# A change to a kernel

A Trainium2 kernel in Tile. Each change is traced through the code before it is run; then its result is given, and at the end why.

## The inputs

From the reference program:

~~~python
kernel_name = 'mk_decoder_preln_d1_seqx_r4_682b52'
~~~

The reference program's inputs, by name, type and shape:

~~~text
x: float32 [8, 512, 256]
ctx_1024: float32 [8, 64, 256]
mask_BxSxS2_if1: int32 [8, 512, 64]
L0_attn_w_qkv: float32 [768, 256]
L0_attn_w_out: float32 [256, 256]
L0_xattn_Wq: float32 [256, 256]
L0_xattn_bq: float32 [256]
L0_xattn_Wk: float32 [256, 256]
L0_xattn_bk: float32 [256]
L0_xattn_Wv: float32 [256, 256]
L0_xattn_bv: float32 [256]
L0_xattn_Wo: float32 [256, 256]
L0_xattn_bo: float32 [256]
L0_ffn_Wqkv: float32 [768, 256]
L0_ffn_bqkv: float32 [768]
L0_ffn_Wo: float32 [256, 256]
L0_ffn_bo: float32 [256]
L0_ffn_g1: float32 [256]
L0_ffn_be1: float32 [256]
L0_ffn_g2: float32 [256]
L0_ffn_be2: float32 [256]
L0_ffn_Wg: float32 [8, 256]
L0_ffn_W1: float32 [8, 256, 1024]
L0_ffn_b1: float32 [8, 1024]
L0_ffn_W2: float32 [8, 1024, 256]
L0_ffn_b2: float32 [8, 256]
~~~

## The kernel

This version passes the check below.

~~~python
from contextlib import ExitStack, contextmanager
import concourse.bass as bass
import concourse.tile as tile
from concourse import mybir
from concourse._compat import with_exitstack
F32 = mybir.dt.float32
I32 = mybir.dt.int32
BF16 = mybir.dt.bfloat16
AF = mybir.ActivationFunctionType
ALU = mybir.AluOpType
AX = mybir.AxisListType
PSUM = bass.MemoryType.PSUM
B, S, D = 8, 512, 256
P = 128
NC = S // P
H, HD = 16, 16
NKC = 64
PRE = 16
FH, FHD = 4, 64
E, DF = 8, 1024
NFC = DF // P
GP = P // B
NG = 4
NBLK = S // (GP * NG)
EPS = 1e-5
NEG = -1e30
NGRP = S // GP
NT = (B * S + E * (P - 1)) // P
ROW = 2 * D + 1
FAR = 1 << 20
C_ID, C_CUR, C_TRI, C_BM, C_FM, C_REP, C_REV, C_MISC = (0, 128, 256, 512, 768, 896, 1024, 1032)
C_LT, C_TOK, C_POS, C_TILE, C_128, C_SCAN, C_E4 = (1036, 1164, 1196, 1236, 1276, 1308, 1372)
C_H32, C_OF32, C_SELX, C_QUAD = (1380, 1636, 1892, 2148)
C_N = 2152
@contextmanager
def in_order(tc):
    traced = tc.nc.cur_bb.bb.instructions
    before = len(traced)
    yield
    et = mybir.EngineType
    last = {et.PE: None, et.DVE: None, et.Activation: None, et.Pool: None}
    for i in list(traced)[before:]:
        if i.engine in last:
            if last[i.engine] is not None:
                tc.add_manual_dep(
                    i,
                    last[i.engine].name,
                    mybir.DependencyInfo(mybir.DependencyClass.NoSync, mybir.DependencyReason.DATA),
                    reason="in_order",
                )
            last[i.engine] = i
def in_steps(works):
    step = 0
    works = sorted(works, key=lambda w: w[0])
    active = []
    while works or active:
        while works and works[0][0] <= step:
            active.insert(0, works.pop(0)[1])
        for w in list(active):
            if next(w, StopIteration) is StopIteration:
                active.remove(w)
        step += 1
@with_exitstack
def decoder_kernel(ctx: ExitStack, tc: tile.TileContext, a: dict, out: bass.AP):
    nc = tc.nc
    dram = ctx.enter_context(tc.tile_pool(name="dram", bufs=1, space=bass.MemoryType.DRAM))
    const = ctx.enter_context(tc.tile_pool(name="const", bufs=1))
    small = ctx.enter_context(tc.tile_pool(name="small", bufs=4))
    x2d = dram.tile([B, S, D], F32, name="x2d")
    rows_d = dram.tile([E * B * S, ROW], I32, name="rows_d")
    cst = const.tile([P, C_N], F32, name="cst")
    nc.sync.dma_start(cst, a["consts"])
    ident = cst[:, C_ID : C_ID + P]
    blk = cst[:, C_BM : C_BM + P]
    mask_e = cst[:, C_MISC : C_MISC + 1]
    mask_o = cst[:, C_MISC + 1 : C_MISC + 2]
    upto_q = const.tile([P, P], I32, name="upto_q")
    nc.vector.tensor_copy(upto_q, cst[:, C_TRI : C_TRI + P])
    upto_k = cst[:, C_TRI + P : C_TRI + 2 * P]
    nhalf = const.tile([P, NG], F32, name="nhalf")
    nc.gpsimd.memset(nhalf, -0.5)
    def row_bcast(pool, name):
        t = pool.tile([P, D], F32, name="bc_" + name)
        nc.sync.dma_start(t, a[name].partition_broadcast(P))
        return t
    def col(pool, ap, n, name):
        t = pool.tile([P, n], F32, name="col_" + name)
        nc.sync.dma_start(t, ap.rearrange("(c p) -> p c", p=P), allow_slow_non_contiguous=True)
        return t
    def weights(pool, name):
        n = a[name].shape[1]
        t = pool.tile([P, 2, n], F32, name="w_" + name)
        nc.sync.dma_start(t, a[name].rearrange("(k p) o -> p k o", p=P))
        return t
    def layernorm(dst, src):
        st = small.tile([P, NG, 6], F32, tag="st")
        mv = small.tile([P, NG, 2], F32, tag="mv")
        rs = small.tile([P, NG], F32, tag="rs")
        for i in range(NG):
            nc.vector.bn_stats(st[:, i, :], src[:, i, :])
        for i in range(NG):
            nc.vector.bn_aggr(mv[:, i, :], st[:, i, :])
        nc.vector.tensor_scalar(rs, mv[:, :, 1], EPS, None, ALU.add)
        nc.gpsimd.tensor_tensor(rs, rs, nhalf, ALU.pow)
        for i in range(NG):
            nc.vector.tensor_scalar(
                dst[:, i, :], src[:, i, :], mv[:, i, 0:1], rs[:, i : i + 1], ALU.subtract, ALU.mult
            )
    def transposed(dst, src, pool):
        for hf in range(2):
            ps = pool.tile([P, NG, P], F32, tag="m")
            for i in range(NG):
                nc.tensor.transpose(ps[:, i, :], src[:, i, hf * P : (hf + 1) * P], ident)
            if hf == 0:
                nc.vector.tensor_copy(dst[:, hf, :], ps.rearrange("p i t -> p (i t)"))
            else:
                nc.scalar.copy(dst[:, hf, :], ps.rearrange("p i t -> p (i t)"))
    def project(ps, w, o0, xT):
        for k in range(2):
            nc.tensor.matmul(ps, w[:, k, o0 : o0 + P], xT[:, k, :], start=k == 0, stop=k == 1)
    def project_rows(ps, w, o0, xT, t0):
        for k in range(2):
            nc.tensor.matmul(
                ps, xT[:, k, t0 : t0 + P], w[:, k, o0 : o0 + D], start=k == 0, stop=k == 1
            )
    with ExitStack() as p1:
        ps_a = p1.enter_context(tc.tile_pool(name="ps_a", bufs=2, space=PSUM))
        ps_m = p1.enter_context(tc.tile_pool(name="ps_m", bufs=4, space=PSUM))
        wp = p1.enter_context(tc.tile_pool(name="wp1", bufs=1))
        act = p1.enter_context(tc.tile_pool(name="act", bufs=2))
        one = p1.enter_context(tc.tile_pool(name="one", bufs=1))
        sp = p1.enter_context(tc.tile_pool(name="sp", bufs=4))
        ptp = p1.enter_context(tc.tile_pool(name="ptp", bufs=2))
        tmp = p1.enter_context(tc.tile_pool(name="tmp", bufs=4))
        wqkv = weights(wp, "wqkv")
        wout = weights(wp, "wout")
        xwk = weights(wp, "xwk")
        xwv = weights(wp, "xwv")
        xwq = weights(wp, "xwq")
        xwo = weights(wp, "xwo")
        xbk = col(wp, a["xbk"], 2, "xbk")
        xbq = col(wp, a["xbq"], 2, "xbq")
        xbv = row_bcast(wp, "xbv")
        xbo = row_bcast(wp, "xbo")
        ident_b = wp.tile([P, P], BF16, name="ident_b")
        nc.vector.tensor_copy(ident_b, ident)
        twice_b = wp.tile([NKC, 2, NKC], BF16, name="twice_b")
        nc.vector.tensor_copy(
            twice_b, cst[:NKC, C_ID : C_ID + NKC].unsqueeze(1).to_broadcast([NKC, 2, NKC])
        )
        selx_b = wp.tile([P, 2, P], BF16, name="selx_b")
        nc.vector.tensor_copy(
            selx_b, cst[:, C_SELX : C_SELX + 2 * P].rearrange("p (f k) -> p f k", f=2)
        )
        nxs = []
        for i in range(2):
            nxs.append(wp.tile([P, 2, 4, 32], BF16, name=f"nx{i}"))
            nc.gpsimd.memset(nxs[i], 0.0)
        heads32 = cst[:, C_H32 : C_H32 + 8 * 32].rearrange("p (j h) -> p j h", j=8)
        of32 = cst[:, C_OF32 : C_OF32 + 2 * P].rearrange("p (f d) -> p f d", f=2)
        kc = wp.tile([P, 2, B, 2, NKC], F32, name="kc")
        vc = wp.tile([P, B, H // 2, 2 * HD], F32, name="vc")
        nc.gpsimd.memset(vc, 0.0)
        ctxT = one.tile([P, 2, B * NKC], F32, tag="xT", name="ctxT")
        nc.sync.dma_start(ctxT, a["ctxT"].rearrange("(k p) t -> p k t", p=P))
        for hf in range(2):
            ps = ps_m.tile([P, 512], F32, tag="m")
            project(ps, xwk, hf * P, ctxT)
            for r, mask in enumerate((mask_e, mask_o)):
                nc.vector.tensor_scalar(
                    kc[:, hf, :, r, :],
                    ps.rearrange("p (b k) -> p b k", k=NKC),
                    xbk[:, hf : hf + 1],
                    mask,
                    ALU.add,
                    ALU.mult,
                )
        for b in range(B):
            ps = ps_m.tile([P, 512], F32, tag="m")
            for r in range(2):
                for k in range(2):
                    nc.tensor.matmul(
                        ps[r * 64 : (r + 1) * 64, :D],
                        ctxT[:, k, b * NKC : (b + 1) * NKC],
                        xwv[:, k, :],
                        start=k == 0,
                        stop=k == 1,
                    )
            for r in range(2):
                rows = slice(r * 64, (r + 1) * 64)
                nc.vector.tensor_tensor(
                    vc[rows, b, :, r * HD : (r + 1) * HD],
                    ps[rows, :D].rearrange("p (j d) -> p j d", d=2 * HD)[:, :, r * HD : (r + 1) * HD],
                    xbv[rows].rearrange("p (j d) -> p j d", d=2 * HD)[:, :, r * HD : (r + 1) * HD],
                    ALU.add,
                )
        vzs = []
        for i in range(2):
            vzs.append(wp.tile([P, NC, 2, D], F32, name=f"vz{i}"))
            nc.gpsimd.memset(vzs[i], 0.0)
        rows = [slice(32 * j, 32 * j + 32) for j in range(4)]
        state = [{} for _ in range(B)]
        def self_projections(b):
            t = state[b]
            t["x"] = xb = act.tile([P, NC, D], F32, tag="xb", bufs=3, name=f"xb{b}")
            nc.sync.dma_start(xb, a["x"][b].rearrange("(c p) d -> p c d", p=P))
            yield
            xn = one.tile([P, NC, D], F32, tag="xn", name=f"xn{b}")
            layernorm(xn, xb)
            yield
            xT = one.tile([P, 2, S], F32, tag="xT", name=f"xT{b}")
            transposed(xT, xn, ps_m)
            yield
            t["q"] = qT = act.tile([P, 2, S], F32, tag="qT", name=f"qT{b}")
            for hf in range(2):
                ps = ps_m.tile([P, 512], F32, tag="m")
                project(ps, wqkv, hf * P, xT)
                nc.scalar.activation(qT[:, hf, :], ps, AF.Copy, scale=0.25)
            yield
            t["k"] = kz = act.tile([P, 2, 2, S], F32, tag="kz", name=f"kz{b}")
            for hf in range(2):
                ps = ps_m.tile([P, 512], F32, tag="m")
                project(ps, wqkv, D + hf * P, xT)
                nc.vector.tensor_scalar(kz[:, hf, 0, :], ps, mask_e, None, ALU.mult)
                nc.scalar.activation(kz[:, hf, 1, :], ps, AF.Copy, scale=mask_o)
            yield
            t["v"] = vz = vzs[b % 2]
            def of_heads(t, r):
                return t.rearrange("p c (j r d) -> p c j r d", r=2, d=HD)[:, :, :, r, :]
            for c2 in range(NC // 2):
                ps = ps_m.tile([P, 2, D], F32, tag="m")
                for i in range(2):
                    project_rows(ps[:, i, :], wqkv, 2 * D, xT, (2 * c2 + i) * P)
                vc2 = vz[:, 2 * c2 : 2 * c2 + 2]
                nc.vector.tensor_copy(of_heads(vc2[:, :, 0, :], 0), of_heads(ps, 0))
                nc.scalar.copy(of_heads(vc2[:, :, 1, :], 1), of_heads(ps, 1))
            yield
            t["dv"] = dz = act.tile([P, NC - 1, 2, D], F32, tag="dz", name=f"dz{b}")
            for c in range(1, NC):
                nc.gpsimd.tensor_tensor(dz[:, c - 1], vz[:, c], vz[:, c - 1], ALU.subtract)
            t["kg"] = kg = act.tile([P, 2, P], F32, tag="kg", name=f"kg{b}")
            t["vg"] = vg = act.tile([P, 2, P], F32, tag="vg", name=f"vg{b}")
            ps = ps_m.tile([P, 2, P], F32, tag="m")
            for hf in range(2):
                for r in range(2):
                    nc.tensor.matmul(
                        ps[:, hf, :],
                        cst[:PRE, C_REP : C_REP + P],
                        vz[:PRE, 0, r, hf * P : (hf + 1) * P],
                        start=r == 0,
                        stop=r == 1,
                    )
                nc.vector.tensor_tensor(
                    kg[:, hf, :].rearrange("p (j r k) -> p j r k", r=2, k=PRE),
                    kz[:, hf, :, :PRE].unsqueeze(1).to_broadcast([P, 4, 2, PRE]),
                    blk.rearrange("p (j r k) -> p j r k", r=2, k=PRE),
                    ALU.mult,
                )
            nc.vector.tensor_tensor(
                vg, ps, blk.unsqueeze(1).to_broadcast([P, 2, P]), ALU.mult
            )
            t["o"] = act.tile([P, 2, S], F32, tag="oT", name=f"oT{b}")
        def add_output(b, w, oT):
            xb = state[b]["x"]
            for c2 in range(NC // 2):
                ps = ps_m.tile([P, 2, D], F32, tag="m")
                for i in range(2):
                    project_rows(ps[:, i, :], w, 0, oT, (2 * c2 + i) * P)
                sl = xb[:, 2 * c2 : 2 * c2 + 2, :]
                nc.vector.tensor_tensor(sl, ps, sl, ALU.add)
        def self_output(b):
            add_output(b, wout, state[b]["o"])
            yield
        def self_heads(b, c, hf):
            t = state[b]
            qT, kz, vz, dz, kg, vg, oT = (t[k] for k in ("q", "k", "v", "dv", "kg", "vg", "o"))
            q0 = c * P
            nk = P if c == 0 else P + PRE
            s = sp.tile([P, 8, P + PRE], F32, tag="s")
            nw = 1 if c == 0 else 2
            ps = []
            for jj in range(2):
                tl = ps_a.tile([P, 2, 512], F32, tag="a", name=f"sc{jj}")
                ps.append(tl[:, :, : 2 * nw * P].rearrange("p j (r w k) -> p j r w k", r=2, w=nw))
            for j in range(4):
                nc.tensor.matmul(
                    ps[j // 2][:, j % 2].rearrange("p r w k -> p r (w k)"),
                    qT[rows[j], hf, q0 : q0 + P],
                    kz[rows[j], hf, :, q0 + P - nw * P : q0 + P],
                    start=True,
                    stop=True,
                )
            if c > 0:
                pq = ps_m.tile([P, 8, PRE], F32, tag="m", name="pq")
                nc.tensor.matmul(
                    pq.rearrange("p h k -> p (h k)"),
                    qT[:, hf, q0 : q0 + P],
                    kg[:, hf, :],
                    start=True,
                    stop=True,
                )
            for jj in range(2):
                s4 = s[:, 4 * jj : 4 * jj + 4, :P].rearrange("p (j r) k -> p j r k", r=2)
                if c == 0:
                    nc.vector.tensor_tensor(
                        s4,
                        ps[jj][:, :, :, 0, :],
                        cst[:, C_CUR : C_CUR + P].unsqueeze(1).unsqueeze(1).to_broadcast([P, 2, 2, P]),
                        ALU.add,
                    )
                else:
                    nc.scalar.copy(s4, ps[jj][:, :, :, 0, :])
                    nc.vector.copy_predicated(
                        s4,
                        upto_q.unsqueeze(1).unsqueeze(1).to_broadcast([P, 2, 2, P]),
                        ps[jj][:, :, :, 1, :],
                    )
            if c > 0:
                nc.scalar.copy(s[:, :, P:], pq)
            if c == 1:
                nc.gpsimd.tensor_tensor(
                    s[:PRE, :, :PRE],
                    s[:PRE, :, :PRE],
                    cst[:PRE, C_CUR : C_CUR + PRE].unsqueeze(1).to_broadcast([PRE, 8, PRE]),
                    ALU.add,
                )
            nm = tmp.tile([P, 8], F32, tag="nm")
            nc.vector.tensor_reduce(nm, s[:, :, :nk], AX.X, ALU.max, negate=True)
            yield
            sm = tmp.tile([P, 8], F32, tag="sm")
            for h in range(8):
                nc.scalar.activation(
                    s[:, h, :nk],
                    s[:, h, :nk],
                    AF.Exp,
                    bias=nm[:, h : h + 1],
                    accum_out=sm[:, h : h + 1],
                )
            yield
            if c:
                sg = tmp.tile([P, 8, PRE], F32, tag="sg")
                nc.gpsimd.tensor_copy(sg, s[:, :, P:])
            rc = tmp.tile([P, 8], F32, tag="rc")
            nc.vector.reciprocal(rc, sm)
            pT = ptp.tile([P, 8, P], F32, tag="pT")
            pc = ptp.tile([P, 8, P], F32, tag="pc", name="pc") if c else pT
            for jj in range(2):
                hs = slice(4 * jj, 4 * jj + 4)
                pt = ps_m.tile([P, 4, P], F32, tag="m", name="pt")
                for h in range(4):
                    nc.tensor.transpose(pt[:, h, :], s[:, 4 * jj + h, :P], ident)
                if jj == 0:
                    nc.vector.tensor_copy(pT[:, hs, :], pt)
                else:
                    nc.scalar.copy(pT[:, hs, :], pt)
                if c:
                    nc.gpsimd.tensor_tensor(
                        pc[:, hs, :],
                        pT[:, hs, :],
                        upto_k.unsqueeze(1).to_broadcast([P, 4, P]),
                        ALU.mult,
                    )
            rx = tmp.tile([P, 8, HD], F32, tag="rx")
            nc.gpsimd.tensor_copy(rx, rc.unsqueeze(2).to_broadcast([P, 8, HD]))
            if c:
                pg = ps_m.tile([P, P], F32, tag="m", name="pg")
                nc.tensor.transpose(pg, sg.rearrange("p h k -> p (h k)"), ident)
                pgT = tmp.tile([P, P], F32, tag="pgT")
                nc.vector.tensor_copy(pgT, pg)
            yield
            ar = ps_m.tile([P, 2, P], F32, tag="m", name="ar")
            av = ar[:, 0, :]
            if c:
                nc.tensor.matmul(av, vg[:, hf, :], pgT, start=True, stop=False, skip_group_check=True)
            terms = [(vz[:, c], pT)] if c == 0 else [(vz[:, c - 1], pT), (dz[:, c - 1], pc)]
            for i, (v, p) in enumerate(terms):
                for r in range(2):
                    for j in range(4):
                        cols = hf * P + 32 * j
                        nc.tensor.matmul(
                            av[rows[j], :],
                            v[:, r, cols : cols + 32],
                            p[:, 2 * j + r, :],
                            start=c == 0 and r == 0,
                            stop=i == len(terms) - 1 and r == 1,
                            skip_group_check=True,
                        )
            nc.tensor.matmul(
                ar[:, 1, :], rx.rearrange("p h d -> p (h d)"), ident, start=True, stop=True,
                skip_group_check=True,
            )
            rT = tmp.tile([P, P], F32, tag="rT")
            nc.scalar.copy(rT, ar[:, 1, :])
            yield
            nc.vector.tensor_tensor(oT[:, hf, q0 : q0 + P], av, rT, ALU.mult)
        def context_start(b):
            t = state[b]
            xb = t["x"]
            xn = one.tile([P, NC, D], F32, tag="xn", name=f"yn{b}")
            layernorm(xn, xb)
            yield
            xT = one.tile([P, 2, S], F32, tag="xT", name=f"yT{b}")
            transposed(xT, xn, ps_m)
            mi = one.tile([P, NC, NKC], I32, tag="mi", name=f"mi{b}")
            nc.sync.dma_start(mi, a["mask"][b].rearrange("(c p) k -> p c k", p=P))
            t["mq"] = mq = one.tile([P, NC, NKC], BF16, tag="mq", name=f"mq{b}")
            nc.gpsimd.tensor_scalar(mq, mi, 0.0, NEG, ALU.is_equal, ALU.mult)
            yield
            t["xq"] = qT = one.tile([P, 2, S], F32, tag="xqT", name=f"xqT{b}")
            for hf in range(2):
                ps = ps_m.tile([P, 512], F32, tag="m")
                project(ps, xwq, hf * P, xT)
                nc.vector.tensor_scalar(
                    qT[:, hf, :], ps, xbq[:, hf : hf + 1], 0.25, ALU.add, ALU.mult
                )
            t["mT"] = one.tile([P, S], BF16, tag="mT", name=f"mT{b}")
            mj = one.tile([NKC, S], I32, tag="mj", name=f"mj{b}")
            nc.sync.dma_start(mj, a["maskT"][b])
            t["mk"] = mk = one.tile([NKC, S], BF16, tag="mk", name=f"mk{b}")
            nc.gpsimd.tensor_scalar(mk, mj, 0.0, NEG, ALU.is_equal, ALU.mult)
            t["xp"] = {}
            yield
            nc.gpsimd.tensor_tensor(xb, xb, xbo.unsqueeze(1).to_broadcast([P, NC, D]), ALU.add)
        def context_maxima(b, cc):
            t = state[b]
            qT = t["xq"]
            ps = [ps_a.tile([P, 2, 2, 4, NKC], F32, tag="a", name=f"xq{jj}") for jj in range(2)]
            for i in range(2):
                for hf in range(2):
                    for j in range(4):
                        nc.tensor.matmul(
                            ps[j // 2][:, j % 2, i, 2 * hf : 2 * hf + 2, :],
                            qT[rows[j], hf, (2 * cc + i) * P : (2 * cc + i + 1) * P],
                            kc[rows[j], hf, b],
                            start=i == hf == 0,
                            stop=False,
                            skip_group_check=True,
                        )
            for j in range(4):
                for i in range(2):
                    nc.tensor.matmul(
                        ps[j // 2][:, j % 2, i],
                        ident_b,
                        t["mq"][:, 2 * cc + i, :].unsqueeze(1).to_broadcast([P, 4, NKC]),
                        start=False,
                        stop=i == 1,
                        skip_group_check=True,
                    )
            nm = tmp.tile([P, 4, 2, 4], F32, tag="xnm")
            for jj in range(2):
                nc.vector.tensor_reduce(
                    nm[:, 2 * jj : 2 * jj + 2], ps[jj], AX.X, ALU.max, negate=True
                )
            nx = nxs[cc]
            nmv = nm.rearrange("p j i x -> p i j x")
            nc.vector.tensor_copy(nx[:, :, :, 0:8:2], nmv)
            nc.vector.tensor_tensor(nx[:, :, :, 1:8:2], nmv, nx[:, :, :, 0:8:2], ALU.subtract)
            yield
            pm = ps_m.tile([P, 2, P], BF16, tag="m", name="pm")
            for i in range(2):
                nc.tensor.transpose(pm[:, i, :], nx[:, i].rearrange("p j x -> p (j x)"), ident_b)
            nc.scalar.copy(
                t["mT"][:, 2 * cc * P : 2 * (cc + 1) * P], pm.rearrange("p i q -> p (i q)")
            )
        def context_scores(b, hf):
            t = state[b]
            qT = t["xq"]
            ps = [ps_a.tile([P, 2, S], F32, tag="a", name=f"xk{jj}") for jj in range(2)]
            for j in range(4):
                nc.tensor.matmul(
                    ps[j // 2][:, j % 2],
                    kc[rows[j], hf, b].rearrange("p r k -> p (r k)"),
                    qT[rows[j], hf, :],
                    start=True,
                    stop=False,
                )
            for j in range(4):
                nc.tensor.matmul(
                    ps[j // 2][:, j % 2],
                    twice_b.rearrange("p r k -> p (r k)"),
                    t["mk"],
                    start=False,
                    stop=False,
                )
            for j in range(4):
                nc.tensor.matmul(
                    ps[j // 2][:, j % 2],
                    selx_b[rows[j], hf, :],
                    t["mT"][rows[j], :],
                    start=False,
                    stop=True,
                )
            for jj in range(2):
                p = ptp.tile([P, 2, S], F32, tag="xp", bufs=4, name="xp")
                nc.scalar.activation(p, ps[jj], AF.Exp)
                t["xp"][hf, jj] = p
            yield
        def context_end(b):
            t = state[b]
            oT = one.tile([P, 2, S], F32, tag="xoT", name=f"xoT{b}")
            den = ps_m.tile([P, P], F32, tag="m", name="den")
            for hf in range(2):
                av = ps_m.tile([P, S], F32, tag="m", name="xav")
                for j in range(4):
                    nc.tensor.matmul(
                        av[rows[j], :],
                        vc[:, b, 4 * hf + j, :],
                        t["xp"][hf, j // 2][:, j % 2, :],
                        start=True,
                        stop=True,
                        skip_group_check=True,
                    )
                nc.scalar.copy(oT[:, hf, :], av)
            for hf in range(2):
                for j in range(4):
                    for c in range(NC):
                        nc.tensor.matmul(
                            den[rows[c], :],
                            heads32[:, 4 * hf + j, :],
                            t["xp"][hf, j // 2][:, j % 2, c * P : (c + 1) * P],
                            start=hf == j == 0,
                            stop=hf == 1 and j == 3,
                            skip_group_check=True,
                        )
            rd = tmp.tile([P, P], F32, tag="rd", bufs=1)
            nc.vector.reciprocal(rd, den)
            rz = one.tile([P, NC, P], F32, tag="rz", name=f"rz{b}")
            nc.gpsimd.tensor_tensor(
                rz,
                rd.unsqueeze(1).to_broadcast([P, NC, P]),
                cst[:, C_QUAD : C_QUAD + NC].unsqueeze(2).to_broadcast([P, NC, P]),
                ALU.mult,
            )
            yield
            for hf in range(2):
                ps = ps_m.tile([P, S], F32, tag="m")
                nc.tensor.matmul(
                    ps, of32[:, hf, :], rz.rearrange("p c q -> p (c q)"), start=True, stop=True
                )
                nc.vector.tensor_tensor(oT[:, hf, :], ps, oT[:, hf, :], ALU.mult)
            yield
            add_output(b, xwo, oT)
            nc.sync.dma_start(x2d[b].rearrange("(c p) d -> p c d", p=P), t["x"])
        works = []
        for b in range(B):
            s0 = 12 * b + 8
            works.append((s0 - 8, self_projections(b)))
            for u, at in enumerate((0, 1, 2, 3, 4, 5, 6, 9)):
                works.append((s0 + at, self_heads(b, u // 2, u % 2)))
            works.append((s0 + 14, self_output(b)))
            works.append((s0 + 15, context_start(b)))
            works.append((s0 + 19, context_maxima(b, 0)))
            works.append((s0 + 20, context_maxima(b, 1)))
            works.append((s0 + 22, context_scores(b, 0)))
            works.append((s0 + 23, context_scores(b, 1)))
            works.append((s0 + 24, context_end(b)))
        with in_order(tc):
            in_steps(works)
    wp = ctx.enter_context(tc.tile_pool(name="wp2", bufs=1))
    g2, be2 = (row_bcast(wp, n) for n in ("g2", "be2"))
    w2 = wp.tile([P, E, NFC, D], F32, name="w2")
    ones = wp.tile([P, P], F32, name="ones")
    nc.gpsimd.memset(ones, 1.0)
    seen0 = wp.tile([P, E], F32, name="seen0")
    nc.gpsimd.memset(seen0, 0.0)
    def over_tiles(row):
        return row.unsqueeze(1).to_broadcast([P, NG, D])
    seens = [seen0]
    with ExitStack() as p2:
        ps_a = p2.enter_context(tc.tile_pool(name="ps_a2", bufs=2, space=PSUM))
        ps_m = p2.enter_context(tc.tile_pool(name="ps_m2", bufs=4, space=PSUM))
        wf = p2.enter_context(tc.tile_pool(name="wf", bufs=1))
        fx = p2.enter_context(tc.tile_pool(name="fx", bufs=2))
        fs = p2.enter_context(tc.tile_pool(name="fs", bufs=3))
        state = [{} for _ in range(NBLK)]
        def block_load(n):
            state[n]["x"] = x2 = fx.tile([P, NG, D], F32, tag="x2", bufs=3, name=f"x2_{n}")
            for g in range(NG):
                p0 = (n * NG + g) * GP
                nc.sync.dma_start(x2[:, g, :], x2d[:, p0 : p0 + GP, :])
        block_load(0)
        fwqkv = weights(wf, "fwqkv")
        fwo = weights(wf, "fwo")
        fbqkv = col(wf, a["fbqkv"][: 2 * D], 4, "fbqkv")
        fbv = wf.tile([P, D], F32, name="fbv")
        nc.sync.dma_start(fbv, a["fbqkv"][2 * D :].partition_broadcast(P))
        fbo = row_bcast(wf, "fbo")
        g1, be1 = (row_bcast(wf, n) for n in ("g1", "be1"))
        wg = weights(wf, "wg")
        fbq = wf.tile([P, 2], F32, name="fbq")
        nc.vector.tensor_scalar(fbq, fbqkv[:, :2], 0.125, None, ALU.mult)
        ident_b = wf.tile([P, P], BF16, name="fident_b")
        nc.vector.tensor_copy(ident_b, ident)
        fm_b = wf.tile([P, P], BF16, name="fm_b")
        nc.vector.tensor_copy(fm_b, cst[:, C_FM : C_FM + P])
        def norm(dst, src):
            st = small.tile([P, NG, 6], F32, tag="st")
            mv = small.tile([P, NG, 2], F32, tag="mv")
            rs = small.tile([P, NG], F32, tag="rs")
            for i in range(NG):
                nc.vector.bn_stats(st[:, i, :], src[:, i, :])
            for i in range(NG):
                nc.vector.bn_aggr(mv[:, i, :], st[:, i, :])
            nc.vector.tensor_scalar(rs, mv[:, :, 1], EPS, None, ALU.add)
            nc.gpsimd.tensor_tensor(rs, rs, nhalf, ALU.pow)
            yield
            for i in range(NG):
                nc.vector.tensor_scalar(
                    dst[:, i, :], src[:, i, :], mv[:, i, 0:1], rs[:, i : i + 1], ALU.subtract, ALU.mult
                )
        def block_start(n):
            t = state[n]
            x2 = t["x"]
            xn = fx.tile([P, NG, D], F32, tag="xn", bufs=1, name=f"fxn_{n}")
            yield from norm(xn, x2)
            if n + 2 < NBLK:
                block_load(n + 2)
            yield
            xT = fx.tile([P, 2, 512], F32, tag="xT", bufs=1, name=f"fxT_{n}")
            transposed(xT, xn, ps_m)
            t["yr"] = yr = fx.tile([P, NG, ROW], F32, tag="y", bufs=5, name=f"y_{n}")
            nc.gpsimd.tensor_tensor(yr[:, :, :D], xn, over_tiles(fbo), ALU.add)
            yield
            t["q"], t["k"], t["v"] = [], [], []
            for hf in range(2):
                ps = ps_m.tile([P, 512], F32, tag="m")
                project(ps, fwqkv, hf * P, xT)
                q = fx.tile([P, 512], F32, tag="q", bufs=4)
                nc.scalar.activation(q, ps, AF.Identity, bias=fbq[:, hf : hf + 1], scale=0.125)
                t["q"].append(q)
                ps = ps_m.tile([P, 512], F32, tag="m")
                project(ps, fwqkv, D + hf * P, xT)
                k = fx.tile([P, 512], F32, tag="k", bufs=4)
                nc.scalar.activation(k, ps, AF.Identity, bias=fbqkv[:, 2 + hf : 3 + hf])
                t["k"].append(k)
                yield
            for gg in range(NG // 2):
                ps = ps_m.tile([P, 2, D], F32, tag="m")
                for i in range(2):
                    project_rows(ps[:, i, :], fwqkv, 2 * D, xT, (2 * gg + i) * P)
                v = fx.tile([P, 2, D], F32, tag="v", bufs=4)
                nc.vector.tensor_tensor(v, ps, fbv.unsqueeze(1).to_broadcast([P, 2, D]), ALU.add)
                t["v"].append(v)
            nc.gpsimd.tensor_tensor(yr[:, :, D : 2 * D], x2, over_tiles(be2), ALU.add)
            nc.gpsimd.tensor_copy(
                yr[:, :, 2 * D], cst[:, C_TOK + n * NG : C_TOK + (n + 1) * NG]
            )
        def group(n, g):
            t = state[n]
            t0 = g * P
            ps = ps_a.tile([P, 2, 512], F32, tag="a")
            sc = ps.rearrange("p r (f k) -> p r f k", k=P)[:, :, :2]
            for r in range(2):
                nc.tensor.matmul(
                    sc[:, r],
                    ident_b,
                    fm_b.unsqueeze(1).to_broadcast([P, 2, P]),
                    start=True,
                    stop=False,
                    skip_group_check=True,
                )
            for hf in range(2):
                for r in range(2):
                    rows = slice(64 * r, 64 * r + 64)
                    nc.tensor.matmul(
                        sc[:, r, hf],
                        t["q"][hf][rows, t0 : t0 + P],
                        t["k"][hf][rows, t0 : t0 + P],
                        start=False,
                        stop=True,
                        skip_group_check=True,
                    )
            nm = small.tile([P, 2, 2], F32, tag="fnm")
            nc.vector.tensor_reduce(nm, sc, AX.X, ALU.max, negate=True)
            yield
            s = fs.tile([P, 2, 2, P], F32, tag="s")
            sm = small.tile([P, 2, 2], F32, tag="fsm")
            for r in range(2):
                for hf in range(2):
                    nc.scalar.activation(
                        s[:, r, hf],
                        sc[:, r, hf],
                        AF.Exp,
                        bias=nm[:, r, hf : hf + 1],
                        accum_out=sm[:, r, hf : hf + 1],
                    )
            yield
            nc.vector.reciprocal(sm, sm)
            nc.gpsimd.tensor_tensor(s, s, sm.unsqueeze(3).to_broadcast([P, 2, 2, P]), ALU.mult)
            yield
            pt = ps_m.tile([P, FH, P], F32, tag="m")
            for r in range(2):
                for hf in range(2):
                    nc.tensor.transpose(pt[:, 2 * r + hf, :], s[:, r, hf, :], ident)
            pT = fs.tile([P, FH, P], F32, tag="pT")
            nc.scalar.copy(pT, pt)
            yield
            av = ps_m.tile([P, 2, P], F32, tag="m")
            for hf in range(2):
                for r in range(2):
                    nc.tensor.matmul(
                        av[64 * r : 64 * r + 64, hf, :],
                        t["v"][g // 2][:, g % 2, (2 * hf + r) * FHD : (2 * hf + r + 1) * FHD],
                        pT[:, 2 * r + hf, :],
                        start=True,
                        stop=True,
                    )
            oT = fs.tile([P, 2, P], F32, tag="oT")
            nc.scalar.copy(oT, av)
            yield
            ps = ps_m.tile([P, D], F32, tag="m")
            project_rows(ps, fwo, 0, oT, 0)
            y = t["yr"][:, g, :D]
            nc.vector.tensor_tensor(y, ps, y, ALU.add)
        def block_end(n):
            yr = state[n]["yr"]
            y = yr[:, :, :D]
            yield from norm(y, y)
            nc.gpsimd.tensor_tensor(y, y, over_tiles(g1), ALU.mult)
            yield
            nc.gpsimd.tensor_tensor(y, y, over_tiles(be1), ALU.add)
            yield
            yT = fx.tile([P, 2, 512], F32, tag="yT", bufs=1, name=f"fyT_{n}")
            transposed(yT, y, ps_m)
            yield
            ps = ps_m.tile([P, NG, E], F32, tag="m")
            for g in range(NG):
                for k in range(2):
                    nc.tensor.matmul(
                        ps[:, g, :], yT[:, k, g * P : (g + 1) * P], wg[:, k, :], start=k == 0, stop=k == 1
                    )
            lg = small.tile([P, NG, E], F32, tag="lg")
            nc.vector.tensor_copy(lg, ps)
            top = small.tile([P, NG], F32, tag="top")
            mk = small.tile([P, NG, E], F32, tag="emk")
            for i in range(2):
                nc.vector.tensor_reduce(top, lg, AX.X, ALU.max)
                nc.vector.tensor_tensor(
                    mk, lg, top.unsqueeze(2).to_broadcast([P, NG, E]), ALU.is_equal
                )
                if i == 0:
                    rev = cst[:, C_REV : C_REV + E].unsqueeze(1).to_broadcast([P, NG, E])
                    nc.vector.tensor_tensor(lg, mk, rev, ALU.mult)
            before = []
            for g in range(NG):
                before.append(seens[-1])
                nseen = small.tile([P, E], F32, tag="seen", bufs=10, name=f"seen{n}_{g}")
                nc.vector.tensor_tensor(nseen, seens[-1], mk[:, g, :], ALU.add)
                seens.append(nseen)
            yield
            pr = ps_m.tile([P, NG, E], F32, tag="m")
            for g in range(NG):
                nc.tensor.matmul(
                    pr[:, g, :], cst[:, C_LT : C_LT + P], mk[:, g, :], start=True, stop=False
                )
                nc.tensor.matmul(pr[:, g, :], ones, before[g], start=False, stop=True)
            rk = small.tile([P, NG, E], F32, tag="rk")
            nc.vector.tensor_tensor(
                rk, pr, cst[:, C_E4 : C_E4 + E].unsqueeze(1).to_broadcast([P, NG, E]), ALU.add
            )
            nc.vector.tensor_tensor(rk, rk, mk, ALU.mult)
            slot = small.tile([P, NG], F32, tag="slot")
            nc.vector.tensor_reduce(slot, rk, AX.X, ALU.add)
            sloti = small.tile([P, NG], I32, tag="sloti")
            nc.vector.tensor_copy(sloti, slot)
            for g in range(NG):
                nc.gpsimd.indirect_dma_start(
                    out=rows_d,
                    out_offset=bass.IndirectOffsetOnAxis(ap=sloti[:, g : g + 1], axis=0),
                    in_=yr[:, g, :].bitcast(I32),
                    in_offset=None,
                )
        def expert_weights():
            for e in range(E):
                nc.sync.dma_start(w2[:, e], a["W2"][e].rearrange("(c p) d -> p c d", p=P))
                yield
        block_load(1)
        works = [(9, expert_weights())]
        for n in range(NBLK):
            works.append((4 * n, block_start(n)))
            for g in range(NG):
                works.append((4 * n + 6 + g, group(n, g)))
            works.append((4 * n + 15, block_end(n)))
        with in_order(tc):
            in_steps(works)
    seen = seens[-1]
    ps_f = ctx.enter_context(tc.tile_pool(name="ps_f", bufs=4, space=PSUM))
    ps_m = ctx.enter_context(tc.tile_pool(name="ps_m3", bufs=4, space=PSUM))
    ws = ctx.enter_context(tc.tile_pool(name="ws", bufs=3))
    mo = ctx.enter_context(tc.tile_pool(name="mo", bufs=2))
    tb = []
    for i in range(3):
        tb.append(wp.tile([P, ROW], F32, name=f"tb{i}"))
        nc.gpsimd.memset(tb[i], 0.0)
    pn = ps_m.tile([P, E], F32, tag="m")
    nc.tensor.matmul(pn, ones, seen, start=True, stop=True)
    cnt = wp.tile([P, E], F32, name="cnt")
    nc.vector.tensor_copy(cnt, pn)
    def by_pairs(n, m, name):
        return wp.tile([P, n, m], F32, name=name)
    t8 = by_pairs(E, NGRP, "t8")
    nc.vector.tensor_tensor(
        t8,
        cnt.unsqueeze(2).to_broadcast([P, E, NGRP]),
        cst[:, C_128 : C_128 + NGRP].unsqueeze(1).to_broadcast([P, E, NGRP]),
        ALU.is_gt,
    )
    nt = wp.tile([P, E], F32, name="nt")
    nc.vector.tensor_reduce(nt, t8, AX.X, ALU.add)
    sc = by_pairs(E, E, "sc")
    nc.vector.tensor_tensor(
        sc,
        nt.unsqueeze(1).to_broadcast([P, E, E]),
        cst[:, C_SCAN : C_SCAN + E * E].rearrange("p (a b) -> p a b", b=E),
        ALU.mult,
    )
    first = wp.tile([P, E], F32, name="first")
    nc.vector.tensor_reduce(first, sc, AX.X, ALU.add)
    last = wp.tile([P, E], F32, name="last")
    nc.vector.tensor_tensor(last, first, nt, ALU.add)
    tiles = cst[:, C_TILE : C_TILE + NT].unsqueeze(2).to_broadcast([P, NT, E])
    own = by_pairs(NT, E, "own")
    nc.vector.tensor_tensor(own, tiles, first.unsqueeze(1).to_broadcast([P, NT, E]), ALU.is_ge)
    past = by_pairs(NT, E, "past")
    nc.vector.tensor_tensor(past, tiles, last.unsqueeze(1).to_broadcast([P, NT, E]), ALU.is_ge)
    ei = wp.tile([P, NT], F32, name="ei")
    nc.vector.tensor_reduce(ei, past, AX.X, ALU.add)
    nc.vector.tensor_scalar(ei, ei, float(E - 1), None, ALU.min)
    eidx = wp.tile([P, NT], I32, name="eidx")
    nc.vector.tensor_copy(eidx, ei)
    nc.vector.tensor_tensor(own, own, past, ALU.subtract)
    off = wp.tile([P, E], F32, name="off")
    nc.vector.scalar_tensor_tensor(
        off, first, -float(P), cst[:, C_E4 : C_E4 + E], ALU.mult, ALU.add
    )
    end = wp.tile([P, E], F32, name="end")
    nc.vector.scalar_tensor_tensor(end, first, float(P), cnt, ALU.mult, ALU.add)
    pos = cst[:, C_POS : C_POS + NT]
    tmp8 = by_pairs(NT, E, "tmp8")
    nc.vector.tensor_tensor(tmp8, own, end.unsqueeze(1).to_broadcast([P, NT, E]), ALU.mult)
    void = wp.tile([P, NT], F32, name="void")
    nc.vector.tensor_reduce(void, tmp8, AX.X, ALU.add)
    nc.vector.tensor_tensor(void, pos, void, ALU.is_ge)
    nc.vector.tensor_scalar(void, void, float(FAR), None, ALU.mult)
    nc.vector.tensor_tensor(tmp8, own, off.unsqueeze(1).to_broadcast([P, NT, E]), ALU.mult)
    src = wp.tile([P, NT], F32, name="src")
    nc.vector.tensor_reduce(src, tmp8, AX.X, ALU.add)
    nc.vector.tensor_tensor(src, src, pos, ALU.add)
    nc.vector.tensor_tensor(src, src, void, ALU.add)
    srci = wp.tile([P, NT], I32, name="srci")
    nc.vector.tensor_copy(srci, src)
    for i in range(NT):
        e_sp = nc.sync.value_load(eidx[0:1, i : i + 1], min_val=0, max_val=E - 1)
        e_pe = nc.tensor.value_load(eidx[0:1, i : i + 1], min_val=0, max_val=E - 1)
        w1 = ws.tile([P, 2, DF], F32, tag="w1", name=f"w1_{i}")
        nc.sync.dma_start(w1, a["W1"][bass.ds(e_sp, 1)].rearrange("o (k p) f -> p (o k) f", p=P))
        b1 = ws.tile([P, NFC], F32, tag="b1", name=f"b1_{i}")
        nc.sync.dma_start(b1, a["b1"][bass.ds(e_sp, 1)].rearrange("o p c -> p (o c)"))
        b2 = ws.tile([P, D], F32, tag="b2", name=f"b2_{i}")
        nc.sync.dma_start(
            b2, a["b2"][bass.ds(e_sp, 1)].to_broadcast([P, D])
        )
        t = tb[i % len(tb)]
        nc.gpsimd.indirect_dma_start(
            out=t.bitcast(I32),
            out_offset=None,
            in_=rows_d,
            in_offset=bass.IndirectOffsetOnAxis(ap=srci[:, i : i + 1], axis=0),
            bounds_check=E * B * S - 1,
            oob_is_err=False,
        )
        to = small.tile([P, 1], I32, tag="to")
        nc.vector.tensor_tensor(to, t[:, 2 * D : 2 * D + 1], void[:, i : i + 1], ALU.add)
        pt = ps_m.tile([P, 2, P], F32, tag="m")
        for k in range(2):
            nc.tensor.transpose(pt[:, k, :], t[:, k * P : (k + 1) * P], ident)
        tT = mo.tile([P, 2, P], F32, tag="tT")
        nc.vector.tensor_copy(tT, pt)
        h = mo.tile([P, NFC, P], F32, tag="h")
        for f4 in range(2):
            ps = ps_f.tile([P, 4, P], F32, tag="a")
            for j in range(4):
                f = f4 * 4 + j
                for k in range(2):
                    nc.tensor.matmul(
                        ps[:, j, :], w1[:, k, f * P : (f + 1) * P], tT[:, k, :], start=k == 0, stop=k == 1
                    )
            for j in range(4):
                f = f4 * 4 + j
                if f4 == 0:
                    nc.scalar.activation(h[:, f, :], ps[:, j, :], AF.Relu, bias=b1[:, f : f + 1])
                else:
                    nc.vector.tensor_scalar(h[:, f, :], ps[:, j, :], b1[:, f : f + 1], 0.0, ALU.add, ALU.max)
        ps = ps_m.tile([P, D], F32, tag="m")
        for f in range(NFC):
            nc.tensor.matmul(
                ps, h[:, f, :], w2[:, bass.ds(e_pe, 1), f, :].rearrange("p o d -> p (o d)"), start=f == 0, stop=f == NFC - 1
            )
        r = mo.tile([P, D], F32, tag="r")
        nc.gpsimd.tensor_tensor(r, t[:, :D], b2, ALU.add)
        nc.vector.tensor_tensor(r, ps, r, ALU.add)
        st = small.tile([P, 6], F32, tag="st1")
        mv = small.tile([P, 2], F32, tag="mv1")
        nc.vector.bn_stats(st, r)
        nc.vector.bn_aggr(mv, st)
        rs = small.tile([P, 1], F32, tag="rs1")
        nc.vector.tensor_scalar(rs, mv[:, 1:2], EPS, None, ALU.add)
        nc.gpsimd.tensor_tensor(rs, rs, nhalf[:, :1], ALU.pow)
        nc.vector.tensor_scalar(r, r, mv[:, 0:1], rs, ALU.subtract, ALU.mult)
        nc.gpsimd.tensor_tensor(r, r, g2, ALU.mult)
        nc.vector.tensor_tensor(r, r, t[:, D : 2 * D], ALU.add)
        nc.gpsimd.indirect_dma_start(
            out=out.rearrange("b s d -> (b s) d"),
            out_offset=bass.IndirectOffsetOnAxis(ap=to, axis=0),
            in_=r,
            in_offset=None,
            bounds_check=B * S - 1,
            oob_is_err=False,
        )
def _constants():
    import numpy as np
    i = np.arange(P)
    c = np.zeros((P, C_N), np.float32)
    c[:, C_ID : C_ID + P] = np.eye(P)
    far = np.float32(NEG)
    cur = np.where(i[None, :] <= i[:, None], 0, far)
    c[:, C_CUR : C_CUR + P] = cur
    upto = i[None, :] <= i[:, None]
    c[:, C_TRI : C_TRI + P] = upto
    c[:, C_TRI + P : C_TRI + 2 * P] = upto.T
    c[:, C_BM : C_BM + P] = i[:, None] // HD == i[None, :] // HD
    c[:, C_FM : C_FM + P] = np.where(i[:, None] % GP == i[None, :] % GP, 0, far)
    c[:PRE, C_REP : C_REP + P] = i[:PRE, None] == i[None, :] % PRE
    c[:, C_REV : C_REV + E] = np.arange(E, 0, -1)
    c[:, C_LT : C_LT + P] = i[:, None] < i[None, :]
    c[:, C_TOK : C_TOK + NGRP] = (i // GP * S + i % GP)[:, None] + GP * np.arange(NGRP)
    c[:, C_POS : C_POS + NT] = i[:, None] + P * np.arange(NT)
    c[:, C_TILE : C_TILE + NT] = np.arange(NT)
    c[:, C_128 : C_128 + NGRP] = P * np.arange(NGRP)
    c[:, C_SCAN : C_SCAN + E * E] = (np.arange(E)[None, :] < np.arange(E)[:, None]).reshape(-1)
    c[:, C_E4 : C_E4 + E] = B * S * np.arange(E)
    h32 = np.arange(32) % H
    for j in range(H // 2):
        c[:, C_H32 + 32 * j : C_H32 + 32 * (j + 1)] = h32[None, :] == 2 * j + i[:, None] // NKC
    for hf in range(2):
        c[:, C_OF32 + hf * P : C_OF32 + (hf + 1) * P] = i[:, None] % 32 == hf * 8 + i[None, :] // HD
    for hf in range(2):
        c[:, C_SELX + hf * P : C_SELX + (hf + 1) * P] = (
            i[:, None] % 32 // 2 == 2 * hf + i[None, :] // NKC
        )
    c[:, C_QUAD : C_QUAD + NC] = i[:, None] // 32 == np.arange(NC)
    c[:, C_MISC] = i // HD % 2 == 0
    c[:, C_MISC + 1] = i // HD % 2 == 1
    return c
def build(nc, arrays):
    args = {
        name: nc.dram_tensor(f"in_{name}", v.shape, mybir.dt.from_np(v.dtype), kind="ExternalInput").ap()
        for name, v in arrays.items()
    }
    out = nc.dram_tensor("out_0", (B, S, D), F32, kind="ExternalOutput").ap()
    with tile.TileContext(nc) as tc:
        decoder_kernel(tc, args, out)
def layout(i):
    import numpy as np
    def t(name):
        return np.ascontiguousarray(np.asarray(i[name]).T)
    def v(name):
        return np.ascontiguousarray(np.asarray(i[name]))
    return {
        "consts": _constants(),
        "x": v("x"),
        "mask": v("mask_BxSxS2_if1"),
        "maskT": np.ascontiguousarray(v("mask_BxSxS2_if1").transpose(0, 2, 1)),
        "ctxT": np.ascontiguousarray(v("ctx_1024").reshape(B * NKC, D).T),
        "wqkv": t("L0_attn_w_qkv"),
        "wout": t("L0_attn_w_out"),
        "xwq": t("L0_xattn_Wq"),
        "xbq": v("L0_xattn_bq"),
        "xwk": t("L0_xattn_Wk"),
        "xbk": v("L0_xattn_bk"),
        "xwv": t("L0_xattn_Wv"),
        "xbv": v("L0_xattn_bv"),
        "xwo": t("L0_xattn_Wo"),
        "xbo": v("L0_xattn_bo"),
        "fwqkv": t("L0_ffn_Wqkv"),
        "fbqkv": v("L0_ffn_bqkv"),
        "fwo": t("L0_ffn_Wo"),
        "fbo": v("L0_ffn_bo"),
        "g1": v("L0_ffn_g1"),
        "be1": v("L0_ffn_be1"),
        "g2": v("L0_ffn_g2"),
        "be2": v("L0_ffn_be2"),
        "wg": t("L0_ffn_Wg"),
        "W1": v("L0_ffn_W1"),
        "b1": np.ascontiguousarray(v("L0_ffn_b1").reshape(E, NFC, P).transpose(0, 2, 1)),
        "W2": v("L0_ffn_W2"),
        "b2": v("L0_ffn_b2"),
    }
def kernel(**inputs):
    import concourse.bacc as bacc
    from concourse.bass_utils import run_bass_kernel_spmd
    arrays = layout(inputs)
    nc = bacc.Bacc("TRN2", target_bir_lowering=False, num_devices=1)
    build(nc, arrays)
    r = run_bass_kernel_spmd(nc, [{f"in_{k}": v for k, v in arrays.items()}], core_ids=[0])
    return r.results[0]["out_0"]
~~~

## The check

Each version is built for the chip and then run in the instruction-level simulator with its race detector on. The run must end, and the outputs must be finite and agree with the reference within bounds. A version can fail by a data race, a semaphore race, a deadlock, NaN or inf, wrong values, a read of memory that it has not written, or a refusal by the build. The simulator fills memory that was never written with NaN and refuses most reads of bytes that still belong to an earlier tile. Tile gives a tile its slot at its first write; tiles of one tag take their slots in the order in which the code first writes them, while other ready work may be reordered; a deadlock over slots is found when the kernel is built. The race detector takes semaphore waits and drains, with what follows from them, as order. Queue order serves between TensorE's matmuls and transposes, except in the row-tile case below; on another engine it does not order a compute instruction's write after an earlier compute instruction's read, whatever the distance. It also counts as data races, when nothing orders them, two engines on one PSUM bank and 32-partition quadrant, reads included; two matmuls from different row tiles of one tiling mode into one bank and quadrant; and two Pool instructions in which different Q7 cores both read or both write the same 16 partitions, the cores being counted from each operand's start partition. A wait on an engine's compute instruction covers its earlier compute instructions. Most reads of SBUF or PSUM bytes last written under another tensor's name are refused, padding included.

## Change 1, to the kernel above

~~~diff
--- before.py
+++ after.py
@@ -593,7 +593,7 @@
         nc.vector.tensor_copy(ident_b, ident)
         fm_b = wf.tile([P, P], BF16, name="fm_b")
         nc.vector.tensor_copy(fm_b, cst[:, C_FM : C_FM + P])
-        def norm(dst, src):
+        def norm(dst, src, g=None, be=None):
             st = small.tile([P, NG, 6], F32, tag="st")
             mv = small.tile([P, NG, 2], F32, tag="mv")
             rs = small.tile([P, NG], F32, tag="rs")
@@ -605,9 +605,18 @@
             nc.gpsimd.tensor_tensor(rs, rs, nhalf, ALU.pow)
             yield
             for i in range(NG):
-                nc.vector.tensor_scalar(
-                    dst[:, i, :], src[:, i, :], mv[:, i, 0:1], rs[:, i : i + 1], ALU.subtract, ALU.mult
-                )
+                m, r = mv[:, i, 0:1], rs[:, i : i + 1]
+                if g is None:
+                    nc.vector.tensor_scalar(
+                        dst[:, i, :], src[:, i, :], m, r, ALU.subtract, ALU.mult
+                    )
+                else:
+                    nc.vector.scalar_tensor_tensor(
+                        dst[:, i, :], src[:, i, :], m, g, ALU.subtract, ALU.mult
+                    )
+                    nc.vector.scalar_tensor_tensor(
+                        dst[:, i, :], dst[:, i, :], r, be, ALU.mult, ALU.add
+                    )
         def block_start(n):
             t = state[n]
             x2 = t["x"]
@@ -633,6 +642,8 @@
                 k = fx.tile([P, 512], F32, tag="k", bufs=4)
                 nc.scalar.activation(k, ps, AF.Identity, bias=fbqkv[:, 2 + hf : 3 + hf])
                 t["k"].append(k)
+                if hf == 0:
+                    nc.gpsimd.tensor_tensor(yr[:, :, D : 2 * D], x2, over_tiles(be2), ALU.add)
                 yield
             for gg in range(NG // 2):
                 ps = ps_m.tile([P, 2, D], F32, tag="m")
@@ -641,7 +652,6 @@
                 v = fx.tile([P, 2, D], F32, tag="v", bufs=4)
                 nc.vector.tensor_tensor(v, ps, fbv.unsqueeze(1).to_broadcast([P, 2, D]), ALU.add)
                 t["v"].append(v)
-            nc.gpsimd.tensor_tensor(yr[:, :, D : 2 * D], x2, over_tiles(be2), ALU.add)
             nc.gpsimd.tensor_copy(
                 yr[:, :, 2 * D], cst[:, C_TOK + n * NG : C_TOK + (n + 1) * NG]
             )
@@ -715,10 +725,7 @@
         def block_end(n):
             yr = state[n]["yr"]
             y = yr[:, :, :D]
-            yield from norm(y, y)
-            nc.gpsimd.tensor_tensor(y, y, over_tiles(g1), ALU.mult)
-            yield
-            nc.gpsimd.tensor_tensor(y, y, over_tiles(be1), ALU.add)
+            yield from norm(y, y, g1, be1)
             yield
             yT = fx.tile([P, 2, 512], F32, tag="yT", bufs=1, name=f"fyT_{n}")
             transposed(yT, y, ps_m)
@@ -770,6 +777,8 @@
                     in_=yr[:, g, :].bitcast(I32),
                     in_offset=None,
                 )
+                if g == 1:
+                    yield
         def expert_weights():
             for e in range(E):
                 nc.sync.dma_start(w2[:, e], a["W2"][e].rearrange("(c p) d -> p c d", p=P))
@@ -906,9 +915,8 @@
         rs = small.tile([P, 1], F32, tag="rs1")
         nc.vector.tensor_scalar(rs, mv[:, 1:2], EPS, None, ALU.add)
         nc.gpsimd.tensor_tensor(rs, rs, nhalf[:, :1], ALU.pow)
-        nc.vector.tensor_scalar(r, r, mv[:, 0:1], rs, ALU.subtract, ALU.mult)
-        nc.gpsimd.tensor_tensor(r, r, g2, ALU.mult)
-        nc.vector.tensor_tensor(r, r, t[:, D : 2 * D], ALU.add)
+        nc.vector.scalar_tensor_tensor(r, r, mv[:, 0:1], g2, ALU.subtract, ALU.mult)
+        nc.vector.scalar_tensor_tensor(r, r, rs, t[:, D : 2 * D], ALU.mult, ALU.add)
         nc.gpsimd.indirect_dma_start(
             out=out.rearrange("b s d -> (b s) d"),
             out_offset=bass.IndirectOffsetOnAxis(ap=to, axis=0),
~~~

### Trace

1. Hunks in diff order.
 - `norm` gains `g=None, be=None`.
 - Its second half either keeps the `tensor_scalar`, or issues two `scalar_tensor_tensor` per tile on `dst[:, i, :]` with `g`/`be`.
 - `block_start`: the Pool add `x2 + be2` into `yr[:, :, D : 2 * D]` moves from the v step into the `hf == 0` step. It touches tags "x2" (3 buffers) and "y" (5 buffers).
 - `block_end`: two Pool ops and one `yield` go, and `norm(y, y, g1, be1)` takes their place.
 - `block_end`: a `yield` follows the second `indirect_dma_start`. It touches tags "sloti" and "y", and `rows_d`.
 - Expert loop: three ops on `r` become two DVE ops with `g2`, `rs` and `t[:, D : 2 * D]`.

2. Arithmetic of `norm`. The existing use `scalar_tensor_tensor(off, first, -float(P), cst[...], ALU.mult, ALU.add)` gives the order (in0 op0 scalar) op1 in1. The first new op therefore gives (y − m)·g and the second gives that ·r + be. The old chain was ((y − m)·r)·g1 + be1. These are equal up to fp32 rounding. `block_start` calls `norm(xn, x2)`, so `g is None` and it takes the old form. The local names `m, r` hide nothing that is used later in `norm`.

3. Operands. `dst[:, i, :]` is [128, 256] with tile pitch 513 floats, `g1` and `be1` are [128, 256] F32, and `m` and `r` are [128, 1] F32. All lie in SBUF and start at partition 0. The Trainium skill's VectorE page ties a hang to two SBUF inputs that start in different quadrants; here every start is quadrant 0. Column starts are multiples of 4 bytes. `g1` and `be1` are filled by `row_bcast(wf, n)` before any work starts, under their own tile names.

4. Does the second op read `dst` before the first has landed? The same skill page says the pipeline drain is no read-after-write fence on DVE. Both accesses name the same bytes of `yr`, so the pair is a tracked dependency that gets its semaphore. The input and output of each in-place op match element for element, so no shifted overlap arises. The transposes that used to wait on Pool's add now read `y` after DVE writes, and they are traced against those writes in the same way.

5. Removed Pool ops. Their waits covered DVE → Pool → PE on `y`. The new chain is DVE → PE. The later `indirect_dma_start` reads all of `yr[:, g, :]`: columns 0–255 from DVE, 256–511 from Pool, and 512 from Pool's `tensor_copy`. Each writer is traced before it, so the DMA's wait does not rest on the removed Pool ops.

6. The moved add. `yr` is first written at step 4n+2 by `xn + fbo` and the add now falls in step 4n+3, so the slot is already held. `x2` came from `block_load(n)`, and `be2` from a load before p2. The later Pool ops touch column 512 (`tensor_copy`), and the group adds touch only `[:, g, :D]`. All these operands start at partition 0, so each Q7 core keeps its own 16 partitions.

7. Slots of "x2". For n=0 the load of x2_2 is at step 1, and x2_3 (which reuses x2_0's slot) is loaded in `block_start(1)` at step 5. The last reader of x2_0 was at step 5, and is now at step 3. For n=4, x2_7 is loaded in `block_start(5)` at step 21, and the last read of x2_4 falls in step 19. The lifetime shrinks, so no cycle is added.

8. Slots of "y", by steps of `block_end(n)`.
 - Before: norm 4n+15, scale 16, `be1` add 17, transpose 18, gate 19, rank and scatter 20.
 - Now: norm 15, scale 16, transpose 17, gate 18, rank and scatters 0–1 at 19, scatters 2–3 at 20.
 - y_5 reuses y_0: its first write is at step 22 and y_0's last DMA is issued at step 20.
 - The middle case y_6 after y_1 gives 26 against 24, and the last, y_7 after y_2, gives 30 against 28.
 - The Pool chain of `in_order` has the last scatter ahead of the reusing write, so that write can wait without blocking its own release.

9. Does the new `yield` let `sloti` be overwritten? One `sloti` per block is taken from 4 buffers, and block n+4 takes the slot 16 steps later, at 4n+35, against the last read at 4n+20. The loop variable `g` and the names `yr` and `sloti` belong to the generator frame, so other blocks do not change them. All four scatters still run: `in_steps` drains active generators, and block 7 ends at step 48, inside the `with`.

10. Other tiles held across the shifted yields.
 - "yT" (one buffer) is written at 4n+17 and read at 4n+18; the next write is at 4n+21.
 - "emk" is written at 18 and read at 19, with 4 buffers.
 - "seen" has 10 buffers. Block n takes four at 4n+18, and the matmuls read `before[g]` at 4n+19, before block n+1 takes its own at 4n+22. At n=1 the second block's writes bring the total to 8, and at n=2 positions 9–12 reuse the oldest, whose readers ran at step 19.
 - "mv" and "rs" keep steps 15 and 16 and cross one yield as before, and "st" stays in step 15, with 4 buffers.

11. PSUM. `transposed`, the gate matmuls and `pr` each write and evacuate "m" within one step, in 4 buffers. Moving them by one step changes which tile follows which, but none is held over a yield. "a" in `group` spans one yield and is untouched. The shifted matmuls write slots whose earlier evacuations precede them in trace order, so no slot cycle forms. Live tiles have separate banks.

12. Scatters into `rows_d`. The destinations come from the same `sloti`, in the same order of g. The gathers of the expert loop read `rows_d` through the same tracked tensor after all 32 scatters are traced, so they wait on their completions, including the delayed two.

13. Expert loop. The first op gives (r − mean)·g2, and the second gives that ·rs + t[256:512]. The columns already hold x2 + be2, so the result matches the old one. `rs` is written by Pool's pow and read by DVE as a scalar, which is a tracked cross-engine wait as before. `g2` is loaded in wp2. The final scatter reads `r` after DVE's write, which is again tracked. For i=0, i=1 and i=39 (NT = (4096+1016)//128 = 39 tiles, so the last index is 38, not 39), `r` alternates over 2 buffers and `t` over 3. The next gather into a reused `t` must follow this DVE read, as it followed the old final add. Unfilled rows hold the memset zeros or earlier finite rows, and `void` pushes their output index out of bounds.

14. Numbers. The order of the two multiplications changes the last bits of `y` before gating. A near-tie of logits could flip an expert, but the change is of fp32 rounding size, and nothing printed makes such a tie likely.

15. Weighing. No step yields a fault. The riskiest new access is the scatter of g=2 and 3 a step later, against the reuse of "y". It closes because y_{n+5} is first written at 4n+22 and the scatters are issued at 4n+20. The forecast is a pass, with rounding at the gate as the small remainder.

Verdict before the run: it passes the check (chance of passing: 93 in 100).

### Result

The version passed the check. It also gave the right result on a Trainium2 chip.

## Why change 1 passed

A near version deadlocked:

~~~text
DeadlockException: Deadlock detected!
Tile y_5_8168 (needed by I-8169, InstTensorTensor from kernel.py::631) is waiting for a slot of tag 'y' of pool 'fx' (bufs=5); all of that tag's slots are held by y_0_7175, y_1_7258, y_2_7405, y_3_7618, y_4_7869.
If the tiles on a line above must be live at the same time, raise bufs= for their tag or give some of them another tag.
  line 1011, in kernel: build(nc, arrays)
  line 968, in build: with tile.TileContext(nc) as tc:
~~~

From that version to this one:

~~~diff
--- before.py
+++ after.py
@@ -778,5 +778,6 @@
                     in_offset=None,
                 )
-                yield
+                if g == 1:
+                    yield
         def expert_weights():
             for e in range(E):
~~~

The easiest place to break is tag "y", `bufs=5`: `y_5` needs the slot of `y_0`. From the code, `block_end(0)` starts at step 15. With `if g == 1:` before `yield`, it issues scatters 0 and 1 at step 19 and scatters 2 and 3 at step 20. `block_start(5)` starts at step 20 and first writes `yr` at step 22, in `nc.gpsimd.tensor_tensor(yr[:, :, :D], xn, over_tiles(fbo), ALU.add)`. Both last scatters therefore precede that write on Pool.

The near version yields after every scatter, so they fall at steps 19, 20, 21 and 22. In step 22 `active.insert(0, ...)` runs the newer `block_start(5)` before `block_end(0)`. `in_order` then chains the last scatter of `y_0` behind the Pool write that first needs `y_5`. That write waits for `y_0`, whose release waits for the scatter: a cycle. The message names `y_5` as waiting, `y_0` among the five holders, and an `InstTensorTensor` as the needer, likely the `fbo` add. It does not name the scatter.

The deciding rule comes from the code and the stated Tile behaviour: a slot is taken at the first write and freed after the tile's last use, read or write, while `in_order` fixes Pool's order.

The other edits hold too: `scalar_tensor_tensor` keeps the algebra, and the moved `be2` add falls after the first write of `yr`.

The trace in hindsight. The forecast was right. Step 8 decided it: first write of `y_5` at step 22 against the last scatter of `y_0` at step 20, with `in_order` keeping the scatter ahead. It did not use the newer-first order inside a step, which is what makes a scatter at step 22 fatal.

Step 10 is false in "positions 9–12 reuse the oldest": with 10 buffers, positions 9 and 10 take free ones and only 11 and 12 reuse. The conclusion stands.

Step 13's "i=39" is not a trip; its own bracket gives 38 as the last index.

Step 14's doubt about flipped experts is settled for the tested inputs: the simulator and chip results were both right.

To carry over. When yields are added to a generator under `in_order`, count the step of the last use, read or write, of each reused tile against the first write of the tile that takes its slot, and in a shared step check which generator runs first.
